# A change to a kernel

A Trainium2 kernel in raw Bass. Each change is traced through the code before it is run; then its result is given, and at the end why.

## The inputs

From the reference program:

~~~python
kernel_name = 'mk_gps_d1_gnn_r8_841c73'
~~~

The reference program's inputs, by name, type and shape:

~~~text
x: float32 [6250, 256]
src: int32 [100000]
dst: int32 [100000]
L0_gnn_W_s: float32 [256, 256]
L0_gnn_W_t: float32 [256, 256]
L0_gnn_W_attn: float32 [1, 256]
L0_gnn_W_fc: float32 [256, 256]
L0_gnn_b_fc: float32 [256]
L0_mix_w_qkv: float32 [1536, 256]
L0_mix_w_out: float32 [256, 512]
L0_mix_b_out: float32 [256]
L0_ffn_gate_w: float32 [256, 8]
L0_ffn_gate_b: float32 [8]
L0_ffn_w1: float32 [8, 256, 1024]
L0_ffn_b1: float32 [8, 1024]
L0_ffn_w2: float32 [8, 1024, 256]
L0_ffn_b2: float32 [8, 256]
~~~

## The kernel

This version passes the check below. Parts that the changes do not touch are left out, as marked.

~~~python
import concourse.bass as bass
from concourse import mybir
from contextlib import ExitStack
F32 = mybir.dt.float32
I32 = mybir.dt.int32
ALU = mybir.AluOpType
ACT = mybir.ActivationFunctionType
AX = mybir.AxisListType
P = 128
FLOAT_MAX = 3.4028234663852886e38
BIG = 1.0e30
LN_EPS = 1e-5
SCORE_BOUND = 40.0
SLOPE = 0.2
class Steps:
    def __init__(self, eng, sem):
        self.eng, self.sem, self.base, self.n = eng, sem, 0, 0
    def enter(self, i, first, per_pass):
        self.start, self.per_pass = self.base + self.n, per_pass
        self.base, self.n = self.start + (i - first) * per_pass, 0
    def leave(self, passes):
        assert self.n == self.per_pass, (self.n, self.per_pass)
        self.base, self.n = self.start + passes * self.per_pass, 0
    def done(self, ins):
        self.n += 1
        return ins.then_inc(self.sem, 1)
    def wait(self, but=0):
        self.eng.wait_ge(self.sem, self.base + self.n - but)
    def hold(self, past):
        hold(self.eng, self.sem, self.base + self.n, past)
    def then(self, ins):
        self.done(ins)
        self.wait()
# ... lines 34 to 39 left out
        steps.done(v.scalar_tensor_tensor(out=scratch, in0=scratch, scalar=-0.5, in1=value, op0=ALU.mult, op1=ALU.mult))
    else:
        steps.done(v.scalar_tensor_tensor(out=out, in0=scratch, scalar=1.5, in1=out, op0=ALU.add, op1=ALU.mult))
# ... lines 43 to 47 left out
def wait(eng, sem, value):
    if not isinstance(value, int) or value > 0:
        eng.wait_ge(sem, value)
def hold(eng, sem, value, held):
    if not isinstance(value, int) or value > 0:
        eng.wait_ge(sem, value)
        eng.sem_inc(held, 1)
def at(v, t):
    if isinstance(t, int):
        return v[:, t, :]
    return v[:, bass.ds(t, 1), :].rearrange("p a c -> p (a c)")
def span(t, n):
    return slice(t, t + n) if isinstance(t, int) else bass.ds(t, n)
def graph_transformer_kernel(nc, x, src, dst, W_s, W_t, W_attn, W_fc, b_fc, w_qkv, w_out, b_out,
                             gate_w, gate_b, w1, b1, w2, b2, out):
    N, D = x.shape
    E = src.shape[0]
    NT = (N + P - 1) // P
    NP = NT * P
    TAIL = N - (NT - 1) * P
    PAD_NODE = N if TAIL < P else NP - 1
    HALF = 8
    PASS = 2 * HALF
# ... lines 71 to 78 left out
    HEADS, DH = 8, 64
    INNER = HEADS * DH
    PAIRS = INNER // P
    NE, _, F = w1.shape
    FT = F // P
    CAP = max(1, -(-5 * N // (4 * NE)))
    CT = (CAP + P - 1) // P
    SLOTS = CT * P
# ... lines 87 to 92 stand in the diff
    GROUPS_W = 4
    GROUP_ROWS = P // GROUPS_W
    GROUP_EDGES = HALF * P // GROUPS_W
    ACCS = 4
    ACC_ROWS = NP + P
    assert DC == 2 and NT == PASSES
    node_tab = nc.dram_tensor("node_tab", (NP, NODEW), F32, kind="Internal").ap()
    proj_t = nc.dram_tensor("proj_t", (NP + P, ZW), F32, kind="Internal").ap()
# ... lines 101 to 108 stand in the diff
        def sem(name):
            return ctx.enter_context(nc.semaphore(name))
        s_held = sem("held")
        psum = ctx.enter_context(nc.psum_tensor("psum", [P, 8, 512], F32))
        x_all = sb("x_all", [P, NT, D])
        xn_all = sb("xn_all", [P, NT, D])
        edges = sb("edges", [P, 2, EC], I32)
        attr = sb("attr", [P, 3, EC])
        dst_f = sb("dst_f", [P, EC])
        score_all = sb("score_all", [P, EC])
        ident = sb("ident", [P, P])
# ... lines 120 to 133 left out
        bias_row = sb("bias_row", [1, 2, D])
        w3T = sb("w3T", [P, DC, 3 * D])
        wkvT = sb("wkvT", [P, DC, 2 * INNER])
        woutT = sb("woutT", [P, PAIRS, D])
        wq = sb("wq", [P, PAIRS, D])
        gw = sb("gw", [P, DC, NE])
        gb = sb("gb", [P, NE])
        b1T = sb("b1T", [P, NE * FT])
        tab_max = sb("tab_max", [P, NT])
        tab_sum = sb("tab_sum", [P, NT])
        max_rsum = sb("max_rsum", [P, NT, 2])
# ... lines 145 to 151 stand in the diff
            return eng.value_load(fits[0:1, 0:1], min_val=0, max_val=1)
        class Arena:
            def __init__(self, memory=pool_mem, size=13608):
                self.at, self.memory, self.size = 0, memory, size
            def take(self, *shape):
                n = 1
                for s in shape:
                    n *= s
                v = self.memory[:, self.at:self.at + n]
                self.at += n
                assert self.at <= self.size, self.at
                if len(shape) == 2:
                    v = v.rearrange("p (a b) -> p a b", b=shape[1])
                if len(shape) == 3:
                    v = v.rearrange("p (a b c) -> p a b c", b=shape[1], c=shape[2])
                return v
# ... lines 168 to 199 left out
        s_fill, s_x, s_edges, s_w = sem("fills_done"), sem("x_loaded"), sem("edges_loaded"), sem("weights_loaded")
# ... lines 201 to 208 left out
        s_zero = sem("zeros_stored")
# ... lines 210 to 223 left out
        with nc.Block() as block:
            @block.sync
            def _(sp):
                sp.wait_ge(s_fill, 2)
# ... lines 228 to 231 left out
                sp.dma_start(x_all[:, 0:NT - 1, :], x[0:(NT - 1) * P, :].rearrange("(t p) c -> p t c", p=P)).then_inc(s_x, 16)
                sp.dma_start(x_all[0:TAIL, NT - 1, :], x[(NT - 1) * P:N, :]).then_inc(s_x, 16)
# ... lines 234 to 237 left out
                sp.dma_start(b1_raw[0:NE * FT, :], b1.rearrange("e (f p) -> (e f) p", p=P)).then_inc(s_w, 16)
# ... lines 239 to 244 left out
                sp.wait_ge(s_rf, 1)
                for j, values in enumerate((raw_f[:, 0, :, :], raw_f[:, 1, :, :])):
                    sp.dma_start(edge_rows[j, 0:FULL_B * P * P].rearrange("(b p c) -> p b c", p=P, c=P), values[:, 0:FULL_B, :]).then_inc(s_edges, 16)
                    sp.dma_start(edge_rows[j, FULL_B * P * P:ET * P].rearrange("(p c) -> p c", c=P), values[0:ET - FULL_B * P, FULL_B, :]).then_inc(s_edges, 16)
                for b in range(FULL_B + 1):
                    n = min(P, ET - b * P)
# ... lines 251 to 257 stand in the diff
                    wait(sp, s_pc, 2 * t + 2)
                    wait(sp, s_lin, 3 * t + 3)
                    rows = span(t * P, P)
                    sp.dma_start(node_tab[rows, :], proj[:, slot, 0:2, :].rearrange("p w c -> p (w c)")).then_inc(s_st[slot], 16)
                    sp.dma_start(proj_t[rows, :], proj[:, slot, 2, :]).then_inc(s_st[slot], 16)
                with sp.Fori(0, NT // 2) as i:
# ... lines 264 to 272 stand in the diff
                sp.wait_ge(s_st[1], 32 * (NT // 2))
            @block.gpsimd
            def _(g):
                st = Steps(g, s_pool)
                st.done(g.memset(ident[:, :], 0.0))
                st.done(g.memset(below[:, :], 0.0))
                st.done(g.memset(above[:, :], 0.0))
                st.done(g.iota(count_i[:, :], [[1, P]], base=0, channel_multiplier=0))
                st.then(g.iota(trash_i[:, :], [[0, 1]], base=0, channel_multiplier=1))
                g.affine_select(out=ident[:, :], in_=ident[:, :], compare_op=ALU.not_equal, fill=1.0, base=0,
                                pattern=[[-1, P]], channel_multiplier=1).then_inc(s_const, 1)
                g.affine_select(out=below[:, :], in_=below[:, :], compare_op=ALU.is_ge, fill=1.0, base=0,
                                pattern=[[1, P]], channel_multiplier=-1).then_inc(s_const, 1)
                g.affine_select(out=above[:, :], in_=above[:, :], compare_op=ALU.is_ge, fill=1.0, base=0,
                                pattern=[[-1, P]], channel_multiplier=1).then_inc(s_const, 1)
            @block.vector
            def _(v):
                v.memset(x_all[96:P, NT - 1, :], 0.0).then_inc(s_fill, 1)
                v.memset(raw_e, PAD_NODE).then_inc(s_fill, 1)
                v.memset(proj[:, :, 1, D:ZW], 0.0).then_inc(s_fill, 1)
# ... lines 293 to 299 stand in the diff
                v.wait_ge(s_edges, 96)
                dve.done(v.tensor_copy(raw_f, raw_e))
                dve.then(v.tensor_scalar(raw_lo, raw_e[:, 0, :, :], P - 1, None, ALU.bitwise_and))
                v.tensor_copy(lo_f, raw_lo).then_inc(s_rf, 1)
                v.wait_ge(s_x, 32)
                def measure(t, n):
                    for k in range(n):
                        dve.done(v.bn_stats(stats[:, k, :], at(x_all, t + k)))
                    dve.hold(s_held)
# ... lines 309 to 321 left out
                def norm(t, slot):
                    wait(v, s_tp, t - 1)
                    v.tensor_scalar(xn[:, slot, :], at(x_all, t), at(mean_var, t)[:, 0:1], rstd[:, span(t, 1)],
                                    ALU.subtract, ALU.mult).then_inc(s_xn, 1)
# ... lines 326 to 392 left out
                for q in range(GROUPS_W):
                    v.tensor_scalar(diagonal[0:HALVES, q, :], ident[0:HALVES, 0:HALVES], extremes[0:HALVES, 0, q:q + 1], None, ALU.mult).then_inc(s_ends, 1)
                v.tensor_scalar(diagonal[0:HALVES, GROUPS_W, :], ident[0:HALVES, 0:HALVES], whole_range[0:HALVES, 0:1], None, ALU.mult).then_inc(s_ends, 1)
# ... lines 396 to 479 left out
            def _(act):
                def copies(a, b):
                    for q in range(a, b):
                        act.wait_ge(s_wt, q + 1)
                        d0, d2 = jobs[4 * q][1], jobs[4 * q + 2][1]
                        for k in range(4):
                            ins = act.copy(jobs[4 * q + k][1], psum[:, q % 2, k * P:(k + 1) * P])
                        ins.then_inc(s_wc, 1)
                def take(t, slot):
                    wait(act, s_tp, t + 1)
                    wait(act, s_pj, t - 1)
                    act.copy(at(xn_all, t), psum[:, 6 + slot, 0:D])
                    act.copy(xnT[:, slot, :], psum[:, 6 + slot, 0:D]).then_inc(s_xt, 1)
                def give(t, slot):
                    wait(act, s_pj, t + 1)
                    wait(act, s_st[slot], 16 * t - 16 * slot)
                    act.copy(proj[:, slot, 0:2, 0:D], psum[:, 2 + 2 * slot, :].rearrange("p (w c) -> p w c", c=D)).then_inc(s_pc, 1)
                    act.copy(proj[:, slot, 2, 0:D], psum[:, 3 + 2 * slot, 0:D]).then_inc(s_pc, 1)
                def size(t, slot):
                    wait(act, s_lin, 3 * t + 3)
                    for j in range(2):
                        act.activation(abs_out[:, 2 * slot + j, :], lin_out[:, 2 * slot + j, :], ACT.Abs,
                                       accum_out=bounds[:, span(t, 1), j:j + 1].rearrange("p a c -> p (a c)")).then_inc(s_bd, 1)
# ... lines 503 to 521 left out
                act.copy(b1T[:, :], psum[:, GROUPS % 2, 0:NE * FT]).then_inc(s_wc, 1)
# ... lines 523 to 588 left out
        with nc.Block() as block:
            @block.gpsimd
            def _(g):
                with g.If(windowed(g) > 0):
                    def fetch(k, r):
                        hold(g, s_idx, k + 1, s_held)
                        hold(g, s_kst[r], 4 * (k - r), s_held)
                        for u in range(HALF):
                            if u % GATHERS == 0:
                                hold(g, s_z, HALF * (k - RING) + u + GATHERS, s_held)
                            g.indirect_dma_start(source_rows(r, u, ZW + D), None, node_tab, bass.IndirectOffsetOnAxis(
                                ap=w_idx[r][:, u:u + 1], axis=0)).then_inc(s_in[r][u // GATHERS], 16)
# ... lines 601 to 607 left out
                with g.Else():
                    def half(i, h):
# ... lines 610 to 612 left out
                        def first(u):
                            g.indirect_dma_start(z[:, HALF * h + u, :], None, node_tab, bass.IndirectOffsetOnAxis(
                                ap=idx[h][:, 0, u:u + 1], axis=0)).then_inc(s_zin1[u % LAG], 16)
                        def second(u):
                            hold(g, s_zin1[u % LAG], 16 * (2 * k + u // LAG + 1), s_held)
                            g.indirect_dma_start(z[:, HALF * h + u, :], None, proj_t, bass.IndirectOffsetOnAxis(
                                ap=idx[h][:, 1, u:u + 1], axis=0), compute_op=ALU.add).then_inc(s_zin[HALF * h + u], 16)
# ... lines 620 to 630 left out
            def _(act):
                with act.If(windowed(act) > 0):
# ... lines 633 to 642 left out
                    def bring(i):
                        wait(act, s_kv, 2 * i)
                        act.copy(x_mix, at(xn_all, i)).then_inc(s_xt3, 1)
                    def read(i):
                        wait(act, s_red, i)
                        for j in range(2):
# ... lines 649 to 652 left out
                            if j == 0:
                                wait(act, s_dots, i)
                                act.copy(k_mix, psum[:, 4, :]).then_inc(s_kc, 1)
# ... lines 656 to 666 left out
                with act.Else():
# ... lines 668 to 672 left out
                    def copy_tables(i, h, b):
# ... lines 674 to 676 left out
                        act.copy(tabs[:, 2 * b:2 * b + 2, :], psum[:, 4 + b, 0:2 * TABW].rearrange("p (t c) -> p t c", c=TABW)).then_inc(s_ev, 1)
# ... lines 678 to 701 left out
            def _(pe):
                with pe.If(windowed(pe) > 0):
                    pe.matmul(psum[:, 6, :], zeros[:, 0:P], zeros[:, :], start=True, stop=True)
                    def sum_z(k, h, r, pair):
                        first = 2 * pair
# ... lines 707 to 716 left out
                        for u in range(first, first + 2):
                            if u % GATHERS == 0:
                                wait(pe, s_in[r][u // GATHERS], 4 * GATHERS * (k - r) + 16 * GATHERS)
                            pe.matmul(psum[:, Z_BANK[u % GROUPS_W], 0:ZW], ident[:, :], source_rows(r, u, ZW), start=False, stop=True).then_inc(s_z, 1)
                    def spread(k, h):
                        wait(pe, s_hm, k + 1)
                        wait(pe, s_tread, k - 1)
                        pe.matmul(psum[:, 7, 0:P], half_max[h].to_broadcast([P, P]), ident[:, :], start=True, stop=True).then_inc(s_row, 1)
                    def tables(k, h):
                        wait(pe, s_hot, k + 1)
                        wait(pe, s_vexp, HALF * k + HALF)
                        wait(pe, s_nm, min(k + 2, HALVES) if isinstance(k, int) else k + 2)
# ... lines 729 to 775 left out
                with pe.Else():
                    for b in range(4):
                        pe.matmul(psum[:, 4 + b, 0:2 * TABW], zeros[:, 0:P], zeros[:, 0:2 * TABW], start=True, stop=True).then_inc(s_tab, 1)
                    def half(i, h):
                        k = 2 * i + h
                        for u in range(HALF):
# ... lines 782 to 785 left out
                            row = psum[:, u // 2, (u % 2) * 2 * P:(u % 2) * 2 * P + 2 * P]
# ... lines 787 to 805 left out
            def _(v):
# ... lines 807 to 920 left out
                with v.Else():
# ... lines 922 to 948 left out
                    def half(i, h):
# ... lines 950 to 962 left out
                        for u in range(HALF):
# ... lines 964 to 966 left out
                            row = psum[:, u // 2, (u % 2) * 2 * P:(u % 2) * 2 * P + 2 * P]
# ... lines 968 to 1041 left out
        rows = m.take(PASS, ROWW)
# ... lines 1043 to 1061 left out
        trash = m.take(1)
        m.at = both_paths
# ... lines 1064 to 1084 left out
        s_to, s_wexp, s_win = sem("to_window_ready"), sem("exps_ready"), sem("window_sums_done")
# ... lines 1086 to 1093 left out
        with nc.Block() as block:
            @block.sync
            def _(sp):
                sp.dma_start(node_tab.rearrange("(t p) c -> p t c", p=P)[:, :, ZW + D:NODEW], max_rsum[:, :, :]).then_inc(s_mr, 16)
                with sp.If(windowed(sp) > 0):
                    def lows(k, r):
                        hold(sp, s_loT, k - RING + 1, s_held)
                        sp.dma_start(lo_row[r], edge_rows[2, span(k * HALF * P, KEEP * P)].partition_broadcast(P)).then_inc(s_lor[r], 16)
                    def kept(k, r):
                        hold(sp, s_win, HALF * (k - RING + 1), s_held)
                        sp.dma_start(rows_w[r][:, 0:KEEP, 0:D], kept_rows[span(k, 1), :, :, :].rearrange("k p u c -> p (k u) c")).then_inc(s_kin[r], 16)
                    for k in range(RING):
                        lows(k, k)
                        kept(k, k)
                    with sp.Fori(1, FULL_LOOPS + 1) as i:
                        for r in range(RING):
                            lows(RING * i + r, r)
                            kept(RING * i + r, r)
                    for k in range(RING * (FULL_LOOPS + 1), HALVES):
                        lows(k, k % RING)
                        kept(k, k % RING)
                    for r in range(RING):
                        sp.wait_ge(s_kin[r], 16 * len(range(r, HALVES, RING)))
# ... lines 1117 to 1181 left out
            def _(act):
# ... lines 1183 to 1191 left out
                with act.If(windowed(act) > 0):
                    act.activation(score_all[:, :], score_all[:, :], ACT.Exp, bias=neg_max[:, 1:2]).then_inc(s_wexp, 1)
                    def weights(k, r):
                        h = r % 2
                        wait(act, s_w3, k + 1)
                        wait(act, s_win, HALF * (k - 1))
# ... lines 1198 to 1204 left out
                    def step(k, r):
                        if not isinstance(k, int) or k + 1 < HALVES:
                            weights(k + 1, (r + 1) % RING)
                        wait(act, s_win, HALF * k + HALF)
                        wait(act, s_wacc, 16 * (k - RING + 1))
                        act.copy(window[:, r, :], psum[:, WINDOW_BANK[r], 0:D]).then_inc(s_msg, 1)
# ... lines 1211 to 1218 left out
                with act.Else():
# ... lines 1220 to 1230 left out
                    def give(i, h, u):
# ... lines 1232 to 1235 left out
                        act.copy(msg[:, u, :], psum[:, 2 + u % 2, 0:D]).then_inc(s_msg, 1)
# ... lines 1237 to 1244 left out
            def _(pe):
# ... lines 1246 to 1261 left out
                with pe.If(windowed(pe) > 0):
                    def window_sums(k, r):
                        h = r % 2
                        wait(pe, s_msg, k - RING + 1)
                        for n, u in enumerate(ORDER):
# ... lines 1267 to 1272 left out
                            pe.matmul(psum[:, WINDOW_BANK[r], 0:D], wide_picked[:, HALF * h + u, :], rows_w[r][:, u, 0:D],
                                      start=(n == 0), stop=(n == HALF - 1)).then_inc(s_win, 1)
# ... lines 1275 to 1323 left out
            def _(v):
                def mix_squares(i, dve):
                    wait(v, s_sq, 2 * i + 2)
                    dve.done(v.tensor_reduce(var[:, 0, :], squares[:, 0, :].rearrange("p (h d) -> p h d", d=DH), AX.X, ALU.add))
                    ins = v.tensor_reduce(var[:, 1, :], squares[:, 1, :].rearrange("p (h d) -> p h d", d=DH), AX.X, ALU.add)
                    ins.then_inc(s_red, 1)
# ... lines 1330 to 1338 left out
                def mix_values(i, dve):
                    dve.wait()
                    wait(v, s_dots, i)
                    v.tensor_tensor(v_sb.rearrange("p (h d) -> p h d", d=DH), psum[:, 5, :].rearrange("p (h d) -> p h d", d=DH),
                                    inv_kv.unsqueeze(2).to_broadcast([P, HEADS, DH]), ALU.mult).then_inc(s_nv, 1)
# ... lines 1344 to 1349 left out
                with v.If(windowed(v) > 0):
# ... lines 1351 to 1355 left out
                    def lows(k, r):
# ... lines 1357 to 1359 left out
                        v.tensor_scalar(lo_hotT[h], lo_row[r], row_id[:, :], None, ALU.is_equal).then_inc(s_loT, 1)
                    def indices(k, r):
                        v.tensor_copy(idx_w[r], edges[:, 0, span(HALF * k, HALF)]).then_inc(s_idx, 1)
# ... lines 1363 to 1377 left out
                    def step(k, r):
                        h = r % 2
                        wait(v, s_wacc, 16 * (k - RING + 1))
                        v.tensor_copy(to_window[r], win_nodes[:, span(k, 1)]).then_inc(s_to, 1)
                        wait(v, s_win, HALF * (k - 1))
                        wait(v, s_w3, k + 1)
                        dve.wait()
                        for u in ORDER[:BY_DVE]:
                            v.tensor_scalar(wide_picked[:, HALF * h + u, :], count[:, :], rel[h][:, u:u + 1], wide_alpha[h][:, u:u + 1],
                                            ALU.is_equal, ALU.mult).then_inc(s_pick, 1)
# ... lines 1388 to 1415 left out
                with v.Else():
# ... lines 1417 to 1422 left out
                    def half(i, h):
                        k = 2 * i + h
                        wait(v, s_dr, k + 1)
                        row = [psum[:, u // 4, (u % 4) * P:(u % 4 + 1) * P] for u in range(HALF)]
# ... lines 1427 to 1483 left out
        with nc.Block() as block:
            @block.sync
            def _(sp):
                def loads(n):
                    def load(t, slot):
                        wait(sp, s_sum, t - 1)
                        for a in range(n):
                            sp.dma_start(parts[:, slot, a, :], acc[a][span(t * P, P), :]).then_inc(s_pin[slot], 16)
                        if isinstance(t, int) and t == NT - 1:
                            sp.wait_ge(s_xz, 1)
                            sp.dma_start(x_all[0:TAIL, t, :], x[t * P:N, :]).then_inc(s_pin[slot], 16)
                        else:
                            sp.dma_start(at(x_all, t), x[span(t * P, P), :]).then_inc(s_pin[slot], 16)
                    load(0, 0)
                    load(1, 1)
                    with sp.Fori(1, NT // 2) as i:
                        load(2 * i, 0)
                        load(2 * i + 1, 1)
                    load(NT - 1, 0)
                with sp.If(windowed(sp) > 0):
                    loads(1)
                with sp.Else():
                    loads(ACCS)
            @block.gpsimd
            def _(g):
                def sums(n):
                    st = Steps(g, s_gp)
                    def add(t, slot):
                        wait(g, s_pin[slot], 8 * (n + 1) * (t - slot) + 16 * (n + 1))
                        wait(g, s_xa, t - 1)
                        whole, other = summed[:, slot, 0, :], summed[:, slot, 1, :]
                        if n == 1:
                            g.tensor_tensor(whole, parts[:, slot, 0, :], bias_all, ALU.add).then_inc(s_sum, 1)
                        else:
                            st.done(g.tensor_tensor(other, parts[:, slot, 1, :], bias_all, ALU.add))
                            st.then(g.tensor_tensor(whole, parts[:, slot, 2, :], parts[:, slot, 3, :], ALU.add))
                            st.then(g.tensor_tensor(whole, whole, parts[:, slot, 0, :], ALU.add))
                            g.tensor_tensor(whole, whole, other, ALU.add).then_inc(s_sum, 1)
                    add(0, 0)
                    add(1, 1)
                    with g.Fori(1, NT // 2) as i:
                        st.enter(i, 1, 0 if n == 1 else 6)
                        add(2 * i, 0)
                        add(2 * i + 1, 1)
                    st.leave(NT // 2 - 1)
                    add(NT - 1, 0)
                g.wait_ge(s_foldc, 1)
                with g.If(windowed(g) > 0):
                    sums(1)
                with g.Else():
                    sums(ACCS)
# ... lines 1535 to 1585 left out
            def _(act):
                def take(t, slot):
                    wait(act, s_mm, t - 1)
                    act.copy(x_tile[:, slot, :], at(xn_all, t)).then_inc(s_x4, 1)
                def turn(t, slot):
                    wait(act, s_h, t + 1)
                    act.copy(at(xn_all, t), h_sb[:, slot, :]).then_inc(s_hs, 1)
                    wait(act, s_ht, t + 1)
                    wait(act, s_lg, t - 1)
                    act.copy(hT[:, slot, :], psum[:, 4 + slot, 0:D]).then_inc(s_htc, 1)
                def keep(t, slot):
                    wait(act, s_lg, t + 1)
                    act.copy(at(logits, t), psum[:, 6 + slot, 0:NE]).then_inc(s_lgc, 1)
# ... lines 1599 to 1616 left out
            def _(v):
                v.memset(x_all[96:P, NT - 1, :], 0.0).then_inc(s_xz, 1)
# ... lines 1619 to 1633 left out
                def residual(t, n):
# ... lines 1635 to 1639 left out
                    for k in range(n):
                        v.tensor_tensor(at(x_all, t + k), at(x_all, t + k), summed[:, k, 0, :], ALU.add).then_inc(s_xa, 1)
# ... lines 1642 to 1649 left out
                def normalise(t, slot):
                    wait(v, s_ht, t - 1)
                    wait(v, s_hs, t - 1)
                    v.tensor_scalar(h_sb[:, slot, :], at(x_all, t), at(mean_var, t)[:, 0:1], rstd[:, span(t, 1)],
                                    ALU.subtract, ALU.mult).then_inc(s_h, 1)
# ... lines 1655 to 1673 left out
        expos = m.take(NT, NE)
        probs = m.take(NT, NE)
        chosen = m.take(NT, NE)
        tmp = m.take(NT, NE)
        place_e = m.take(NT, NE)
        totals = m.take(NE, NT)
        upto = m.take(NE, NT)
        red = m.take(NT)
        prob = m.take(NT)
        expert = m.take(NT)
# ... lines 1684 to 1690 stand in the diff
                def wide(a):
# ... lines 1692 to 1697 stand in the diff
                v.tensor_tensor(expos, logits, wide(red), ALU.subtract).then_inc(s_r, 1)
                v.wait_ge(s_re, 1)
                dve.then(v.tensor_reduce(red, expos, AX.X, ALU.add))
                dve.then(v.reciprocal(red, red))
                dve.then(v.tensor_tensor(probs, expos, wide(red), ALU.mult))
                dve.then(v.tensor_reduce(prob, probs, AX.X, ALU.max))
                dve.then(v.tensor_tensor(tmp, probs, wide(prob), ALU.not_equal))
                dve.then(v.scalar_tensor_tensor(out=tmp, in0=tmp, scalar=float(NE), in1=ids, op0=ALU.mult, op1=ALU.add))
                dve.then(v.tensor_reduce(expert, tmp, AX.X, ALU.min))
                v.tensor_tensor(chosen, wide(expert), ids, ALU.is_equal).then_inc(s_r, 1)
                v.wait_ge(s_rm, 1)
                dve.then(v.tensor_copy(totals, psum[:, 1, 0:NT * NE].rearrange("p (t e) -> p e t", e=NE)))
                for e in range(NE):
                    dve.done(v.tensor_tensor_scan(upto[:, e, :], totals[:, e, :], zeros[:, 0:NT], 0.0, ALU.add, ALU.add))
                dve.wait()
                dve.then(v.tensor_tensor(upto, upto, totals, ALU.subtract))
                dve.then(v.tensor_tensor(place_e, upto.rearrange("p e t -> p t e"), psum[:, 0, 0:NT * NE].rearrange("p (t e) -> p t e", e=NE), ALU.add))
                dve.then(v.tensor_tensor(place_e, place_e, chosen, ALU.mult))
                dve.then(v.tensor_reduce(pos, place_e, AX.X, ALU.add))
# ... lines 1717 to 1728 stand in the diff
                act.activation(expos, expos, ACT.Exp).then_inc(s_re, 1)
            @block.tensor
            def _(pe):
                pe.wait_ge(s_r, 2)
                pe.matmul(psum[:, 0, 0:NT * NE], above[:, :], chosen.rearrange("p t e -> p (t e)"), start=True, stop=True)
                pe.matmul(psum[:, 1, 0:NT * NE], ones[:, :], chosen.rearrange("p t e -> p (t e)"), start=True, stop=True).then_inc(s_rm, 1)
            @block.gpsimd
# ... lines 1736 to 1755 stand in the diff
        with nc.Block() as block:
            @block.sync
            def _(sp):
# ... lines 1759 to 1784 stand in the diff
                    wait(pe, s_win[s], 48 * ((e - s) // 2 + 1) if isinstance(e, int) else 24 * (e - s) + 48)
                    for q in range(IG):
# ... lines 1787 to 1793 stand in the diff
                        for n in range(2):
                            G = HG * e + 2 * f + n
                            bank = 2 + (2 * f + n) % 4
                            wait(pe, s_hc, G - 3)
                            for c in range(DC):
                                mm = pe.matmul(psum[:, bank, 0:WIDTH[n]], w1_sb[:, s, c, f * P:(f + 1) * P], inT[:, c, n * 512:n * 512 + WIDTH[n]],
                                               start=(c == 0), stop=(c == DC - 1))
                            mm.then_inc(s_hid, 1)
                    wait(pe, s_hc, HG * e + HG)
                    for j in range(CT):
                        wait(pe, s_yc, CT * e + j - 1)
                        for f in range(FT):
                            mm = pe.matmul(psum[:, 6 + j % 2, 0:D], hid[:, f, j * P:(j + 1) * P], w2_sb[:, s, f * D:(f + 1) * D],
                                           start=(f == 0), stop=(f == FT - 1))
                        mm.then_inc(s_y, 1)
# ... lines 1809 to 1814 left out
            def _(act):
                def expert_(e):
                    for q in range(IG):
                        wait(act, s_it, IG * e + q + 1)
                        wait(act, s_hid, HG * e)
                        c, j = 4 * q // CT, 4 * q % CT
                        act.copy(inT[:, c, j * P:(j + 4) * P], psum[:, q % 2, :]).then_inc(s_itc, 1)
                    for f in range(FT):
                        for n in range(2):
                            G = HG * e + 2 * f + n
                            bank = 2 + (2 * f + n) % 4
                            hold(act, s_hid, G + 1, s_held)
                            hold(act, s_y, CT * e, s_held)
                            act.activation(hid[:, f, n * 512:n * 512 + WIDTH[n]], psum[:, bank, 0:WIDTH[n]], ACT.Relu,
                                           bias=b1T[:, span(e * FT + f, 1)]).then_inc(s_hc, 1)
                expert_(0)
                with act.Fori(1, NE) as i:
# ... lines 1832 to 1900 stand in the diff
def kernel(**inputs):
    import numpy as _np
    import concourse.bacc as _bacc
    from concourse import mybir as _mybir
    from concourse.bass_utils import run_bass_kernel_spmd as _run
# ... lines 1906 to 1915 left out
~~~

## The check

Each version is built for the chip and then run in the instruction-level simulator with its race detector on. The run must end, and the outputs must be finite and agree with the reference within bounds. A version can fail by a data race, a semaphore race, a deadlock, NaN or inf, wrong values, a read of memory that it has not written, or a refusal by the build. The simulator fills memory that was never written with NaN and refuses most reads of bytes that still belong to an earlier tile.

## Change 1, to the kernel above

~~~diff
--- before.py
+++ after.py
@@ -87,6 +87,7 @@
     DC = D // P
     TABW = 3 * NT
     ROWW = D + 2
+    ROWM = D + 2
     NODEW = ZW + ROWW
     KEEP = 6
     RING = 4
@@ -101,8 +102,7 @@
     kept_rows = nc.dram_tensor("kept_rows", (HALVES, P, KEEP, D), F32, kind="Internal").ap()
     edge_rows = nc.dram_tensor("edge_rows", (3, ET * P), F32, kind="Internal").ap()
     acc = [nc.dram_tensor(f"acc{a}", (ACC_ROWS, D), F32, kind="Internal").ap() for a in range(ACCS)]
-    moe_in = nc.dram_tensor("moe_in", (NE * SLOTS + NP, D), F32, kind="Internal").ap()
-    moe_out = nc.dram_tensor("moe_out", (NE * SLOTS, D), F32, kind="Internal").ap()
+    moe_in = nc.dram_tensor("moe_in", (NE * SLOTS + NP, ROWM), F32, kind="Internal").ap()
     with ExitStack() as ctx:
         def sb(name, shape, dt=F32):
             return ctx.enter_context(nc.sbuf_tensor(name, shape, dt))
@@ -145,7 +145,7 @@
         neg_max = sb("neg_max", [P, 2])
         zeros = sb("zeros", [P, 512])
         gate_prob = sb("gate_prob", [P, NT])
-        slot_in = sb("slot_in", [P, NT], I32)
+        token = sb("token", [P, NT], I32)
         slot_out = sb("slot_out", [P, NT], I32)
         pool_mem = sb("pool_mem", [P, 13608])
         def windowed(eng):
@@ -251,7 +251,7 @@
                     by_place = edge_rows[2, b * P * P:(b * P + n) * P].rearrange("(k j g c) -> j k g c", j=HALF // GROUPS_W, g=GROUPS_W, c=P)
                     for j in range(HALF // GROUPS_W):
                         sp.dma_start(by_place[j, :, :, :], lo_f[j:n:HALF // GROUPS_W, b, :]).then_inc(s_edges, 16)
-                sp.wait_ge(s_fill, 3)
+                sp.wait_ge(s_fill, 4)
                 sp.wait_ge(s_dve, 4)
                 sp.dma_start(proj_t[NP:NP + P, :], zeros[:, 0:ZW]).then_inc(s_zt, 16)
                 def store(t, slot):
@@ -264,9 +264,9 @@
                     store(2 * i, 0)
                     store(2 * i + 1, 1)
                 store(NT - 1, 0)
-                for table in (acc[0], moe_in[0:NE * SLOTS, :]):
+                for table, row in ((acc[0], zeros[:, 0:D]), (moe_in[0:NE * SLOTS, 0:D + 2], zeros[:, 512 - D - 2:512])):
                     sp.dma_start(table.rearrange("(t p) c -> p t c", p=P),
-                                 zeros[:, 0:D].unsqueeze(1).to_broadcast([P, table.shape[0] // P, D])).then_inc(s_zero, 16)
+                                 row.unsqueeze(1).to_broadcast([P, table.shape[0] // P, row.shape[1]])).then_inc(s_zero, 16)
                 sp.wait_ge(s_zt, 16)
                 sp.wait_ge(s_edges, 16 * (10 + 2 * (FULL_B + 1)))
                 sp.wait_ge(s_st[0], 32 * (NT // 2 + 1))
@@ -293,7 +293,8 @@
                 dve.done(v.memset(ones[:, :], 1.0))
                 dve.done(v.memset(attn[:, D:D + 1], 1.0))
                 dve.done(v.memset(attn[:, D + 1:ZW], -1.0))
-                dve.done(v.memset(zeros[:, :], 0.0))
+                dve.then(v.memset(zeros[:, :], 0.0))
+                v.memset(zeros[:, 510:511].bitcast(I32), N).then_inc(s_fill, 1)
                 dve.done(v.memset(score_all[:, :], 0.0))
                 dve.done(v.memset(tab_max[:, :], -BIG))
                 dve.done(v.memset(tab_sum[:, :], 0.0))
@@ -1684,7 +1685,13 @@
         pos = m.take(NT)
         kept = m.take(NT)
         trash = m.take(NT)
-        s_r, s_rm, s_re, s_sent = sem("routed"), sem("ranks_ready"), sem("route_exp"), sem("rows_sent")
+        token_f = m.take(NT)
+        SENDS = 4
+        row_out = m.take(SENDS, ROWM)
+        s_r, s_rm, s_re = sem("routed"), sem("ranks_ready"), sem("route_exp")
+        s_sent = [sem(f"row_sent{i}") for i in range(SENDS)]
+        s_rowh = sem("row_h_ready")
+        s_pre = sem("out_prefilled")
         with nc.Block() as block:
             @block.vector
             def _(v):
@@ -1692,6 +1699,8 @@
                     return a.unsqueeze(2).to_broadcast([P, NT, NE])
                 ids = count[:, 0:NE].unsqueeze(1).to_broadcast([P, NT, NE])
                 dve.then(v.tensor_scalar(trash, count[:, 0:NT], float(P), row_id[:, :], ALU.mult, ALU.add))
+                dve.then(v.tensor_copy(token_f, trash))
+                dve.done(v.tensor_copy(token[:, :], token_f))
                 dve.then(v.tensor_scalar(trash, trash, float(NE * SLOTS), None, ALU.add))
                 dve.then(v.tensor_tensor(logits, logits, gb[:, :].unsqueeze(1).to_broadcast([P, NT, NE]), ALU.add))
                 dve.then(v.tensor_reduce(red, logits, AX.X, ALU.max))
@@ -1717,12 +1726,21 @@
                 dve.then(v.tensor_scalar(kept, pos, float(CAP), None, ALU.is_lt))
                 dve.then(v.tensor_tensor(gate_prob[:, :], prob, kept, ALU.mult))
                 dve.then(v.tensor_scalar(expert, expert, float(SLOTS), None, ALU.mult))
-                dve.then(v.scalar_tensor_tensor(out=red, in0=pos, scalar=float(CAP - 1), in1=expert, op0=ALU.min, op1=ALU.add))
-                dve.done(v.tensor_copy(slot_in[:, :], red))
+                dve.then(v.tensor_tensor(red, pos, expert, ALU.add))
                 dve.then(v.tensor_tensor(red, red, trash, ALU.subtract))
                 dve.then(v.tensor_tensor(red, red, kept, ALU.mult))
                 v.tensor_tensor(slot_out[:, :], red, trash, ALU.add).then_inc(s_r, 1)
-                v.wait_ge(s_r, 3)
+                dve.wait()
+                for t in range(NT):
+                    wait(v, s_sent[t % SENDS], 16 * (t // SENDS))
+                    v.tensor_copy(row_out[:, t % SENDS, 0:D], xn_all[:, t, :]).then_inc(s_rowh, 1)
+                    v.tensor_copy(row_out[:, t % SENDS, D:D + 1].bitcast(I32), token[:, t:t + 1]).then_inc(s_rowh, 1)
+                    v.tensor_copy(row_out[:, t % SENDS, D + 1:D + 2], gate_prob[:, t:t + 1]).then_inc(s_rowh, 1)
+            @block.sync
+            def _(sp):
+                sp.dma_start(out[0:(NT - 1) * P, :].rearrange("(t p) c -> p t c", p=P), x_all[:, 0:NT - 1, :]).then_inc(s_pre, 16)
+                sp.dma_start(out[(NT - 1) * P:N, :], x_all[0:TAIL, NT - 1, :]).then_inc(s_pre, 16)
+                sp.wait_ge(s_pre, 32)
             @block.scalar
             def _(act):
                 act.wait_ge(s_r, 1)
@@ -1736,20 +1754,32 @@
             def _(g):
                 g.wait_ge(s_r, 3)
                 for t in range(NT):
-                    g.indirect_dma_start(moe_in, bass.IndirectOffsetOnAxis(ap=slot_out[:, t:t + 1], axis=0), xn_all[:, t, :], None).then_inc(s_sent, 16)
-                g.wait_ge(s_sent, 16 * NT)
+                    wait(g, s_rowh, 3 * t + 3)
+                    g.indirect_dma_start(moe_in, bass.IndirectOffsetOnAxis(ap=slot_out[:, t:t + 1], axis=0), row_out[:, t % SENDS, :],
+                                         None).then_inc(s_sent[t % SENDS], 16)
+                for i in range(SENDS):
+                    g.wait_ge(s_sent[i], 16 * len(range(i, NT, SENDS)))
         m = Arena()
         w1_sb = m.take(2, DC, F)
         w2_sb = m.take(2, FT * D)
-        rows_in = m.take(2, CT * D)
-        y_sb = m.take(2, D)
+        STAGES = 4
+        y = m.take(STAGES, D)
+        high = m.take(STAGES, D)
+        fine = m.take(STAGES, D)
+        bad = m.take(STAGES, D)
+        token_in = m.take(2, CT).bitcast(I32)
+        m = Arena(x_all[:, :, :].rearrange("p t c -> p (t c)"), NT * D)
+        rows_in = m.take(2, CT * ROWM)
+        x_back = m.take(2 * CT, D)
         big = xn_all[:, :, :].rearrange("p t c -> p (t c)")
         hid = big[:, 0:FT * SLOTS].rearrange("p (f s) -> p f s", s=SLOTS)
         inT = big[:, FT * SLOTS:FT * SLOTS + DC * SLOTS].rearrange("p (c s) -> p c s", s=SLOTS)
         b2_all = big[:, (FT + DC) * SLOTS:(FT + DC) * SLOTS + NE * D].rearrange("p (e c) -> p e c", c=D)
         s_win = [sem(f"expert_loaded{i}") for i in range(2)]
-        s_b2, s_it, s_itc, s_hid, s_hc, s_y, s_yc = sem("b2_loaded"), sem("inputs_transposed"), sem("inputs_copied"), sem("hidden_ready"), sem("hidden_done"), sem("y_ready"), sem("y_done")
-        s_ys = [sem(f"y_stored{i}") for i in range(2)]
+        s_b2, s_it, s_itc, s_hid, s_hc, s_y, s_yc = sem("b2_loaded"), sem("inputs_transposed"), sem("inputs_copied"), sem("hidden_ready"), sem("hidden_done"), sem("y_ready"), sem("y_read")
+        s_ys = [sem(f"y_stored{i}") for i in range(STAGES)]
+        s_xb = [sem(f"x_back{i}") for i in range(2)]
+        s_out, s_tok, s_guard = sem("out_rows_ready"), sem("tokens_copied"), sem("guard_steps")
         WIDTH = (512, CAP - 512)
         HG = 2 * FT
         IG = DC * CT // 4
@@ -1759,26 +1789,41 @@
                 sp.dma_start(b2_all, b2.partition_broadcast(P)).then_inc(s_b2, 16)
                 def load(e, s):
                     wait(sp, s_y, CT * (e - 1))
+                    wait(sp, s_out, CT * (e - 1))
                     ei = span(e, 1)
                     sp.dma_start(w1_sb[:, s, :, :], w1[ei, :, :].rearrange("a (c p) f -> p (a c) f", p=P)).then_inc(s_win[s], 16)
                     sp.dma_start(w2_sb[:, s, :].rearrange("p (f d) -> p f d", d=D), w2[ei, :, :].rearrange("a (f p) d -> p (a f) d", p=P)).then_inc(s_win[s], 16)
-                    sp.dma_start(rows_in[:, s, :].rearrange("p (t c) -> p t c", c=D),
+                    sp.dma_start(rows_in[:, s, :].rearrange("p (t c) -> p t c", c=ROWM),
                                  moe_in[span(e * SLOTS, SLOTS), :].rearrange("(t p) c -> p t c", p=P)).then_inc(s_win[s], 16)
-                def store(e, s):
-                    for j in range(CT):
-                        wait(sp, s_yc, CT * e + j + 1)
-                        sp.dma_start(moe_out[span(e * SLOTS + j * P, P), :], y_sb[:, j % 2, :]).then_inc(s_ys[j % 2], 16)
                 load(0, 0)
                 load(1, 1)
-                store(0, 0)
                 with sp.Fori(1, NE // 2) as i:
                     load(2 * i, 0)
-                    store(2 * i - 1, 1)
                     load(2 * i + 1, 1)
-                    store(2 * i, 0)
-                store(NE - 1, 1)
-                for q in range(2):
-                    sp.wait_ge(s_ys[q], 16 * NE * CT // 2)
+            @block.gpsimd
+            def _(g):
+                def bring(e, s):
+                    hold(g, s_tok, e + 1, s_held)
+                    hold(g, s_out, CT * (e - 1), s_held)
+                    for j in range(CT):
+                        g.indirect_dma_start(x_back[:, CT * s + j, :], None, out, bass.IndirectOffsetOnAxis(ap=token_in[:, s, j:j + 1], axis=0),
+                                             bounds_check=N - 1, oob_is_err=False).then_inc(s_xb[s], 16)
+                def send(e, s):
+                    for j in range(CT):
+                        hold(g, s_out, CT * e + j + 1, s_held)
+                        g.indirect_dma_start(out, bass.IndirectOffsetOnAxis(ap=token_in[:, s, j:j + 1], axis=0), y[:, j % STAGES, :], None,
+                                             bounds_check=N - 1, oob_is_err=False).then_inc(s_ys[j % STAGES], 16)
+                bring(0, 0)
+                send(0, 0)
+                bring(1, 1)
+                send(1, 1)
+                with g.Fori(1, NE // 2) as i:
+                    bring(2 * i, 0)
+                    send(2 * i, 0)
+                    bring(2 * i + 1, 1)
+                    send(2 * i + 1, 1)
+                for q in range(STAGES):
+                    g.wait_ge(s_ys[q], 16 * NE * CT // STAGES)
             @block.tensor
             def _(pe):
                 def expert_(e, s):
@@ -1787,7 +1832,7 @@
                         wait(pe, s_itc, IG * e + q - 1)
                         for k in range(4):
                             c, j = (4 * q + k) // CT, (4 * q + k) % CT
-                            mm = pe.transpose(psum[:, q % 2, k * P:(k + 1) * P], rows_in[:, s, j * D + c * P:j * D + (c + 1) * P], ident[:, :])
+                            mm = pe.transpose(psum[:, q % 2, k * P:(k + 1) * P], rows_in[:, s, j * ROWM + c * P:j * ROWM + (c + 1) * P], ident[:, :])
                         mm.then_inc(s_it, 1)
                     wait(pe, s_itc, IG * e + IG)
                     for f in range(FT):
@@ -1832,69 +1877,38 @@
                     expert_(i)
             @block.vector
             def _(v):
-                def expert_(e):
+                dve = Steps(v, s_guard)
+                def expert_(e, s):
+                    wait(v, s_win[s], 48 * ((e - s) // 2 + 1) if isinstance(e, int) else 24 * (e - s) + 48)
+                    for q in range(STAGES):
+                        wait(v, s_ys[q], 16 * (CT // STAGES) * (e - 1))
+                    rows = rows_in[:, s, :].rearrange("p (t c) -> p t c", c=ROWM)
+                    v.tensor_copy(token_in[:, s, :], rows[:, :, D].bitcast(I32)).then_inc(s_tok, 1)
+                    wait(v, s_xb[s], 8 * CT * (e - s) + 16 * CT)
                     for j in range(CT):
+                        q = j % STAGES
                         wait(v, s_y, CT * e + j + 1)
-                        wait(v, s_ys[j % 2], 16 * (CT // 2 * e + j // 2))
-                        v.tensor_tensor(y_sb[:, j % 2, :], psum[:, 6 + j % 2, 0:D], at(b2_all, e), ALU.add).then_inc(s_yc, 1)
+                        wait(v, s_ys[q], 16 * ((CT // STAGES) * e + j // STAGES))
+                        v.tensor_tensor(y[:, q, :], psum[:, 6 + j % 2, 0:D], at(b2_all, e), ALU.add).then_inc(s_yc, 1)
+                        wait(v, s_yc, CT * e + j + 1)
+                        dve.then(v.tensor_scalar(y[:, q, :], y[:, q, :], rows[:, j, D + 1:D + 2], None, ALU.mult))
+                        dve.done(v.tensor_scalar(high[:, q, :], y[:, q, :], FLOAT_MAX, None, ALU.is_gt))
+                        dve.then(v.tensor_scalar(fine[:, q, :], y[:, q, :], 0.0, 0.0, ALU.mult, ALU.is_equal))
+                        dve.then(v.scalar_tensor_tensor(out=bad[:, q, :], in0=y[:, q, :], scalar=-FLOAT_MAX, in1=high[:, q, :], op0=ALU.is_lt,
+                                                        op1=ALU.subtract))
+                        dve.done(v.tensor_scalar(bad[:, q, :], bad[:, q, :], -1.0e4, None, ALU.mult))
+                        dve.hold(s_held)
+                        dve.then(v.copy_predicated(bad[:, q, :], fine[:, q, :].bitcast(I32), y[:, q, :]))
+                        v.tensor_tensor(y[:, q, :], bad[:, q, :], x_back[:, CT * s + j, :], ALU.add).then_inc(s_out, 1)
+                    wait(v, s_tok, e + 1)
                 v.wait_ge(s_b2, 16)
-                expert_(0)
-                with v.Fori(1, NE) as i:
-                    expert_(i)
-        GROUP = 7
-        GROUPS_OUT = NT // GROUP
-        assert GROUPS_OUT * GROUP == NT
-        m = Arena()
-        got = m.take(2, GROUP, D)
-        y = m.take(2, GROUP, D)
-        high = m.take(GROUP, D)
-        bad = m.take(GROUP, D)
-        fine = m.take(GROUP, D)
-        s_got = [sem(f"results_in{p}") for p in range(2)]
-        s_rd, s_o = sem("results_read"), sem("out_ready")
-        s_os = [sem(f"out_stored{p}") for p in range(2)]
-        with nc.Block() as block:
-            @block.gpsimd
-            def _(g):
-                for i in range(GROUPS_OUT):
-                    wait(g, s_rd, i - 1)
-                    for u in range(GROUP):
-                        t = GROUP * i + u
-                        g.indirect_dma_start(got[:, i % 2, u, :], None, moe_out,
-                                             bass.IndirectOffsetOnAxis(ap=slot_in[:, t:t + 1], axis=0)).then_inc(s_got[i % 2], 16)
-            @block.vector
-            def _(v):
-                for i in range(GROUPS_OUT):
-                    wait(v, s_got[i % 2], 16 * GROUP * (i // 2 + 1))
-                    wait(v, s_os[i % 2], 16 * (i // 2))
-                    yg = y[:, i % 2, :, :]
-                    for u in range(GROUP):
-                        t = GROUP * i + u
-                        ins = v.tensor_scalar(yg[:, u, :], got[:, i % 2, u, :], gate_prob[:, t:t + 1], None, ALU.mult)
-                        if u < GROUP - 1:
-                            dve.done(ins)
-                    ins.then_inc(s_rd, 1)
-                    dve.wait()
-                    wait(v, s_rd, i + 1)
-                    dve.done(v.tensor_scalar(high, yg, FLOAT_MAX, None, ALU.is_gt))
-                    dve.then(v.tensor_scalar(fine, yg, 0.0, 0.0, ALU.mult, ALU.is_equal))
-                    dve.then(v.scalar_tensor_tensor(out=bad, in0=yg, scalar=-FLOAT_MAX, in1=high, op0=ALU.is_lt, op1=ALU.subtract))
-                    dve.then(v.tensor_scalar(bad, bad, -1.0e4, None, ALU.mult))
-                    dve.then(v.copy_predicated(bad, fine.bitcast(I32), yg))
-                    v.tensor_tensor(yg, bad, x_all[:, GROUP * i:GROUP * (i + 1), :], ALU.add).then_inc(s_o, 1)
-                    wait(v, s_o, i + 1)
-            @block.sync
-            def _(sp):
-                for i in range(GROUPS_OUT):
-                    sp.wait_ge(s_o, i + 1)
-                    full = GROUP if i < GROUPS_OUT - 1 else GROUP - 1
-                    first = GROUP * i * P
-                    sp.dma_start(out[first:first + full * P, :].rearrange("(t p) c -> p t c", p=P), y[:, i % 2, 0:full, :]).then_inc(s_os[i % 2], 16)
-                    if full < GROUP:
-                        sp.dma_start(out[(NT - 1) * P:N, :], y[0:TAIL, i % 2, GROUP - 1, :]).then_inc(s_os[i % 2], 16)
-                last = (GROUPS_OUT - 1) % 2
-                sp.wait_ge(s_os[last], 16 * ((GROUPS_OUT + 1) // 2 + 1))
-                sp.wait_ge(s_os[1 - last], 16 * (GROUPS_OUT // 2))
+                expert_(0, 0)
+                expert_(1, 1)
+                with v.Fori(1, NE // 2) as i:
+                    dve.enter(i, 1, 2 * 6 * CT)
+                    expert_(2 * i, 0)
+                    expert_(2 * i + 1, 1)
+                dve.leave(NE // 2 - 1)
 _INS = ['x', 'src', 'dst', 'L0_gnn_W_s', 'L0_gnn_W_t', 'L0_gnn_W_attn', 'L0_gnn_W_fc', 'L0_gnn_b_fc', 'L0_mix_w_qkv',
         'L0_mix_w_out', 'L0_mix_b_out', 'L0_ffn_gate_w', 'L0_ffn_gate_b', 'L0_ffn_w1', 'L0_ffn_b1', 'L0_ffn_w2',
         'L0_ffn_b2']
~~~

### Trace

1. The hunks, in order.
 - ROWM = D + 2 widens a `moe_in` row; `moe_out` goes.
 - `slot_in` becomes `token` (same size, I32).
 - `s_fill` wait 3 to 4; the zero fill of `moe_in` takes `zeros[:, 512 - D - 2:512]`; column 510 of `zeros` gets the integer N.
 - Routing: `token_f`, `row_out` (4 slots), `s_sent` as a list, `s_rowh`, `s_pre`; sync stores `x_all` to `out`.
 - Expert stage: `rows_in` and `x_back` laid over `x_all`; `y`, `high`, `fine`, `bad`, `token_in` in the pool; `s_ys` x4, `s_xb`, `s_out`, `s_tok`, `s_guard`.
 - GpSimd gathers old rows of `out` and scatters results; VectorE does the final arithmetic per tile. The last block is removed.

2. Constants. `assert DC == 2` gives D = 256, ROWM = 258. The copy `inT[:, c, j * P:(j + 4) * P]` and `WIDTH = (512, CAP - 512)` fit CT = 8, SLOTS = 1024, CAP at most 1024. NT is odd and a multiple of 7. With CAP = 5N/(4NE) above 896, NT = 21 has no fitting NE, and 35 or 49 do. Over `x_all`: 2*8*258 + 16*256 = 8224 words, against 35*256 = 8960 or more. In the pool, for F = 1024: 4096 + 4096 + 4*1024 + 16 = 12304 of 13608. The routing arena grows by 1032 + NT words; its start is left out, so that sum cannot be formed.

3. Does the N reach the right column? The slice starts at 254; 510 - 254 = 256 = D, the token column, and column 511 stays 0, the gate. `dve.then(v.memset(zeros[:, :], 0.0))` waits before the second memset, so the overlapping writes are ordered. Increments of `s_fill` are x_all, raw_e, proj, then N: four, and sync waits 4 before the fills. `s_dve` still counts ones, attn, attn, zeros = 4.

4. Does column 510 spoil users of zeros? The printed full-width use is `pe.matmul(psum[:, 6, :], zeros[:, 0:P], zeros[:, :])`: its stationary side is zero, and N as fp32 bits is a tiny finite number, so the product is 0. Other printed uses, the `moe_in` fill apart, stop at P, D, ZW, 2 * TABW or NT columns. Left-out uses are not judged.

5. Token numbers. `trash` first holds 128*t + p; `token_f` copies it under `dve.then`, and only then is NE * SLOTS added. `token` is read long after later `dve.then` waits. Padding rows carry numbers of N or more, and empty slots carry N: all fail `bounds_check=N - 1`. Dropping `min` matters only where kept is 0, and there `(red - trash) * kept + trash` gives the trash row.

6. `row_out`: t = 0 to 3 write slots 0 to 3 with no wait; t = 4 waits `s_sent[0]` 16; t = 48 (if NT = 49) waits `s_sent[0]` 16*12, which t = 0, 4, ..., 44 supply. GpSimd waits `s_rowh` 3t + 3, three increments per t on one in-order engine. One transfer per semaphore is in flight. The removed `v.wait_ge(s_r, 3)` fenced `slot_out`; GpSimd's own `g.wait_ge(s_r, 3)` stands, and the block ends with waits on all four `s_sent`.

7. Prefill. Sync writes all N rows of `out` from `x_all` and waits `s_pre` 32 before the block ends. No printed line of that block writes `x_all`. So the loads into `rows_in`, over the same bytes, start after those reads, and the first gather from `out` after those writes. Dropped tokens keep x, as x + 0 was before.

8. Is `x_back` read unwritten where a gather skips a row? Those bytes are `x_all` or an earlier gather: written and finite. The tail partitions were zeroed by `v.memset(x_all[96:P, NT - 1, :], 0.0)`. The result of such a row is dropped by the scatter's bound too.

9. Handshake, expert 0. VectorE waits `s_win[0]` 48, copies tokens (`s_tok` = 1), waits `s_xb[0]` 128. GpSimd passes `s_tok` 1 and issues eight gathers of 16: 128. For j = 4 VectorE waits `s_ys[0]` 16; the send of j = 0 needs `s_out` 1, already given. No cycle. Expert 1: `s_ys` threshold 32*0 is skipped, and GpSimd's `s_out` threshold is 0.
 Expert 2: VectorE wants each `s_ys` at 32, which expert 0's two sends per slot give; sync's load(2, 0) wants `s_y` 8 and `s_out` 8; bring(2) wants `s_tok` 3 and `s_out` 8. Expert 7 (if NE = 8): `s_win[1]` 24*6 + 48 = 192 = 4 loads of 48; `s_xb[1]` 64*6 + 128 = 512 = 4*128. Final `s_ys`: 16*8*8/4 = 256 = 8 experts * 2 * 16.

10. Reuse. `rows_in` has a new reader, VectorE (gate and token), closed by `wait(sp, s_out, CT * (e - 1))`. `token_in` feeds sends of e - 2, closed by `s_ys` at 32(e - 1), and gathers of e - 2, closed by VectorE's own `s_xb` wait. For `y[q]`, j = 0 wants 2e earlier sends and j = 4 wants 2e + 1: right. `high`, `fine`, `bad` of slot q return four tiles later behind that same wait. PSUM banks 6 and 7 are freed by `s_yc`, still incremented by the instruction that reads them.

11. Arithmetic chain. Gate multiply waits `s_yc`; high is done; fine waits both; bad waits; the scaling is done and held; `copy_predicated` waits; the add follows. Counted steps: 6 per tile, 48 per expert, 96 per trip, equal to `2 * 6 * CT`; `enter` starts from 96 after the two unrolled experts, and `leave` asserts 96.

12. Do gathers of expert 1 race with sends of expert 0 on `out`? The sends for j = 4 to 7 are unordered with them: the Trainium skill says two DMAs on one queue are not ordered by it. But each token sits in one kept slot, so the rows differ, and out-of-bound indices touch nothing. The passing code already left its `moe_in` scatters unordered on distinct rows, so whole-table treatment of indirect writes is not what the check did there. How it treats a gather beside a scatter is not shown; the actual bytes are disjoint.

13. Operands. Every new DMA uses SBUF and DRAM only; GpSimd issues the indirect ones. VectorE's add takes one PSUM input. The bitcasts are 4 bytes to 4 bytes, and token values stay below 2^24, so integer copies are exact. Semaphores grow by about six; the full count is left out.

14. Weighing. No printed line yields a fault. The riskiest access is the gather from `out` beside in-flight scatters, closed by distinct tokens and `bounds_check=N - 1`; next is `rows_in` refilled under VectorE, closed by `wait(sp, s_out, CT * (e - 1))`. The forecast is a pass, with residual doubt on the detector's view of `out` and unseen totals.

Verdict before the run: it passes the check (chance of passing: 80 in 100).

### Result

The version passed the check. It also gave the right result on a Trainium2 chip.

## Why change 1 passed

A near version produced NaN or inf:

~~~text
NonfiniteError: moe_in has 90624 nan elements, 17.217898832684824%
~~~

From that version to this one (the hunks that bear on the fault; 6 others are left out):

~~~diff
--- before.py
+++ after.py
@@ -88,5 +88,5 @@
     TABW = 3 * NT
     ROWW = D + 2
-    ROWM = 2 * D + 2
+    ROWM = D + 2
     NODEW = ZW + ROWW
     KEEP = 6
@@ -1746,7 +1746,4 @@
                 act.wait_ge(s_r, 1)
                 act.activation(expos, expos, ACT.Exp).then_inc(s_re, 1)
-                for t in range(NT):
-                    wait(act, s_sent[t % SENDS], 16 * (t // SENDS))
-                    act.copy(row_out[:, t % SENDS, D + 2:ROWM], x_all[:, t, :]).then_inc(s_rowx, 1)
             @block.tensor
             def _(pe):
@@ -1805,4 +1803,10 @@
             @block.gpsimd
             def _(g):
+                def bring(e, s):
+                    hold(g, s_tok, e + 1, s_held)
+                    hold(g, s_out, CT * (e - 1), s_held)
+                    for j in range(CT):
+                        g.indirect_dma_start(x_back[:, CT * s + j, :], None, out, bass.IndirectOffsetOnAxis(ap=token_in[:, s, j:j + 1], axis=0),
+                                             bounds_check=N - 1, oob_is_err=False).then_inc(s_xb[s], 16)
                 def send(e, s):
                     for j in range(CT):
@@ -1888,7 +1897,8 @@
                         dve.then(v.scalar_tensor_tensor(out=bad[:, q, :], in0=y[:, q, :], scalar=-FLOAT_MAX, in1=high[:, q, :], op0=ALU.is_lt,
                                                         op1=ALU.subtract))
-                        dve.then(v.tensor_scalar(bad[:, q, :], bad[:, q, :], -1.0e4, None, ALU.mult))
+                        dve.done(v.tensor_scalar(bad[:, q, :], bad[:, q, :], -1.0e4, None, ALU.mult))
+                        dve.hold(s_held)
                         dve.then(v.copy_predicated(bad[:, q, :], fine[:, q, :].bitcast(I32), y[:, q, :]))
-                        v.tensor_tensor(y[:, q, :], bad[:, q, :], rows[:, j, D + 2:ROWM], ALU.add).then_inc(s_out, 1)
+                        v.tensor_tensor(y[:, q, :], bad[:, q, :], x_back[:, CT * s + j, :], ALU.add).then_inc(s_out, 1)
                     wait(v, s_tok, e + 1)
                 v.wait_ge(s_b2, 16)
~~~

The weak place is the width of a `moe_in` row against the fill that covers empty slots. The fill writes `moe_in[0:NE * SLOTS, 0:D + 2]`, and each expert load reads whole rows, `moe_in[span(e * SLOTS, SLOTS), :]`. With `ROWM = D + 2` the two widths agree: 256 zeros, the integer N and a zero gate. A slot that no token reaches is therefore fully written.

The near version had `ROWM = 2 * D + 2`, which is 514 columns, with the same fill of 258. Its `act.copy(row_out[:, t % SENDS, D + 2:ROWM], x_all[:, t, :])` put x into the other 256, but only for slots that receive a token.

The message fits exactly: 1024 * 514 = 526336 elements, and 90624 / 526336 is the printed percentage. Since 90624 = 354 * 256, the likely read is one expert's load with 354 empty slots. The rule comes from the check: memory that was never written holds NaN.

This version fetches x from `out` in `bring` into `x_back`, and the final add reads that instead of `rows[:, j, D + 2:ROWM]`. Rows that the bounds check skips leave `x_back` with old `x_all` bytes or an earlier gather's row, which are already written. Whether the near version would harm a chip result was not run.

The trace in hindsight. The forecast was right. Steps 3 and 8 carry it: the fill's columns 256 and 257, and written bytes under `x_back`.

Step 3 leaves a gap. It places N and the gate, but never says that the fill's `0:D + 2` must equal the loaded width ROWM, which is the fault of the near version. Step 14 ranked other accesses as riskiest.

The recounts hold: 8224 and 12304 words, 192, 512 and 256 on the semaphores, 96 guard steps a trip, six more semaphores net.

The pass settles the doubts about `out` in step 12, the totals in step 2 and the semaphore count in step 13. Step 2 assumed F = 1024; step 4 left the unprinted uses of `zeros` unjudged.

To carry over. When a change widens the rows of a scattered DRAM table, compare the fill's column range with the width that later loads read, for rows that no scatter reaches.
